# A change to a kernel

A Trainium2 kernel in raw Bass. Each change is traced through the code before it is run; then its result is given, and at the end why.

## The inputs

From the reference program:

~~~python
kernel_name = 'mk_dlrm_tower_d1_rec_r8_c3a659'
~~~

The reference program's inputs, by name, type and shape:

~~~text
dense_ctx: float32 [2048, 16]
ids: int32 [2048, 39]
tbl_0: float32 [1000, 16]
tbl_1: float32 [1250, 16]
tbl_2: float32 [12500, 16]
tbl_3: float32 [12500, 16]
tbl_4: float32 [125000, 16]
tbl_5: float32 [125000, 16]
tbl_6: float32 [1000, 16]
tbl_7: float32 [1000, 16]
tbl_8: float32 [1000, 16]
tbl_9: float32 [125000, 16]
tbl_10: float32 [125000, 16]
tbl_11: float32 [1250, 16]
tbl_12: float32 [1000, 16]
tbl_13: float32 [12500, 16]
tbl_14: float32 [1250, 16]
tbl_15: float32 [1250, 16]
tbl_16: float32 [12500, 16]
tbl_17: float32 [1000, 16]
tbl_18: float32 [1250, 16]
tbl_19: float32 [125000, 16]
tbl_20: float32 [1250, 16]
tbl_21: float32 [1000, 16]
tbl_22: float32 [125000, 16]
tbl_23: float32 [1000, 16]
tbl_24: float32 [125000, 16]
tbl_25: float32 [1000, 16]
tbl_26: float32 [1250, 16]
tbl_27: float32 [1000, 16]
tbl_28: float32 [1250, 16]
tbl_29: float32 [1250, 16]
tbl_30: float32 [1000, 16]
tbl_31: float32 [12500, 16]
tbl_32: float32 [125000, 16]
tbl_33: float32 [1250, 16]
tbl_34: float32 [125000, 16]
tbl_35: float32 [1250, 16]
tbl_36: float32 [1250, 16]
tbl_37: float32 [1000, 16]
tbl_38: float32 [1250, 16]
W_top1: float32 [272, 512]
b_top1: float32 [512]
W_top2: float32 [512, 256]
b_top2: float32 [256]
W_top3: float32 [256, 1]
L0_rec_W0: float32 [1521, 128]
L0_rec_W1: float32 [4992, 128]
~~~

## The kernel

This version passes the check below.

~~~python
import numpy as np
import concourse.bass as bass
from concourse import mybir
from contextlib import ExitStack
F32, BF16, I32 = mybir.dt.float32, mybir.dt.bfloat16, mybir.dt.int32
ACT, ALU = mybir.ActivationFunctionType, mybir.AluOpType
BATCH, FIELDS, DIM = 2048, 39, 16
OUT = 128
DENSE, HID1, HID2 = 16, 512, 256
P = 128
TILE = 128
SUPER = 256
CHUNK = 32
COLS = CHUNK * DIM
N_SUPER = BATCH // SUPER
CHUNKS = SUPER // CHUNK
TILE_CHUNKS = TILE // CHUNK
PARTS = 3
ROWS = PARTS * FIELDS
SHIFTS = FIELDS // 2 + 1
GROUPS = -(-SHIFTS // PARTS)
LAST_ROWS = (SHIFTS - PARTS * (GROUPS - 1)) * FIELDS
SUBS = COLS // P
SUB_SAMPLES = P // DIM
MOMENTS = FIELDS + 1
TURN = DIM // 2
Z_BUFS = 4
SPLIT_AT, TURN_AT = 2, (2, 3)
GATHERED = FIELDS * 16
CONST_COLS = (GROUPS + 1) * ROWS
def group_rows(g):
    return ROWS if g < GROUPS - 1 else LAST_ROWS
def tower(nc, dense_t, ids, tables, pair_w, w1, w_top1a, w_top1b, b_top1, w_top2, b_top2, w_top3,
          select_const, ident_const, mask_const, out):
    ctx = ExitStack()
    with ctx:
        def sb(name, shape, dt=F32):
            return ctx.enter_context(nc.sbuf_tensor(name, shape, dt))
        def sem(name):
            return ctx.enter_context(nc.semaphore(name))
        pair_raw = sb("pair_raw", [ROWS, GROUPS, 2, OUT])
        w0_sb = sb("w0_sb", [ROWS, GROUPS, OUT])
        w1_sb = sb("w1_sb", [OUT, FIELDS, OUT])
        top1a_sb = sb("top1a_sb", [P, 2, HID1])
        top1b_sb = sb("top1b_sb", [DENSE, HID1])
        top2_sb = sb("top2_sb", [P, HID1 // P, HID2])
        top3_sb = sb("top3_sb", [P, HID2 // P])
        bias1_sb = sb("bias1_sb", [P, HID1 // P])
        bias2_sb = sb("bias2_sb", [P, HID2 // P])
        dense_sb = sb("dense_sb", [DENSE, BATCH])
        select_raw = sb("select_raw", [ROWS, CONST_COLS])
        select_sb = sb("select_sb", [ROWS, CONST_COLS], BF16)
        ident_raw = sb("ident_raw", [P, P])
        ident_sb = sb("ident_sb", [P, P], BF16)
        mask_sb = sb("mask_sb", [P, SUB_SAMPLES])
        idx_sb = sb("idx_sb", [P, 2, FIELDS], I32)
        emb = sb("emb", [P, 2, FIELDS * DIM])
        rest = sb("rest", [P, FIELDS * DIM])
        parts = sb("parts", [P, PARTS, FIELDS * DIM], BF16)
        cols = sb("cols", [ROWS, 2, TILE * DIM], BF16)
        base = sb("base", [ROWS, 2, COLS])
        pairs = sb("pairs", [ROWS, Z_BUFS, COLS])
        x1_sb = sb("x1_sb", [P, 2, SUBS * OUT])
        diag = sb("diag", [P, 2, SUBS, SUB_SAMPLES, MOMENTS])
        moments = sb("moments", [OUT, MOMENTS, SUPER])
        res_sb = sb("res_sb", [P, 2, SUPER])
        hid1_sb = sb("hid1_sb", [P, HID1 // P, SUPER])
        hid2_sb = sb("hid2_sb", [P, HID2 // P, SUPER])
        y_sb = sb("y_sb", [1, SUPER])
        shift_ps = [ctx.enter_context(nc.psum_tensor(f"shift_ps{i}", [P, COLS], F32)) for i in range(2)]
        x1_ps = [ctx.enter_context(nc.psum_tensor(f"x1_ps{i}", [P, SUBS * OUT], F32)) for i in range(2)]
        mom_ps = [ctx.enter_context(nc.psum_tensor(f"mom_ps{i}", [P, 512], F32)) for i in range(2)]
        misc_ps = ctx.enter_context(nc.psum_tensor("misc_ps", [P, 512], F32))
        top_ps = ctx.enter_context(nc.psum_tensor("top_ps", [P, 2, SUPER], F32))
        turn_ps = misc_ps[:, :].bitcast(BF16).rearrange("p (d b) -> p d b", b=TILE)
        MOM = SUB_SAMPLES * MOMENTS
        idx_loaded = [sem(f"idx_loaded{t}") for t in range(2)]
        gathered = [sem(f"gathered{t}") for t in range(2)]
        sel_loaded, pair_loaded, w1_loaded, top_loaded = (
            sem("sel_loaded"), sem("pair_loaded"), sem("w1_loaded"), sem("top_loaded"))
        const_ready, ones_ready, w0_ready = sem("const_ready"), sem("ones_ready"), sem("w0_ready")
        high_done, rest_done, middle_done, split_done = (
            sem("high_done"), sem("rest_done"), sem("middle_done"), sem("split_done"))
        turned, cols_done = sem("turned"), sem("cols_done")
        base_sel, base_done = sem("base_sel"), sem("base_done")
        shift_sel, pairs_done, pairs_used = sem("shift_sel"), sem("pairs_done"), sem("pairs_used")
        x1_done = sem("x1_done")
        diag_sel, diag_done = sem("diag_sel"), sem("diag_done")
        mom_sum, mom_done = sem("mom_sum"), sem("mom_done")
        cin2_sum, res_done = sem("cin2_sum"), sem("res_done")
        hid1_sum, hid1_done = sem("hid1_sum"), sem("hid1_done")
        hid2_sum, hid2_done = sem("hid2_sum"), sem("hid2_done")
        y_sum, y_done, y_stored = sem("y_sum"), sem("y_done"), sem("y_stored")
        def at_least(eng, semaphore, value):
            if not isinstance(value, int) or value > 0:
                eng.wait_ge(semaphore, value)
        def over_superblocks(eng, one):
            one(0)
            with eng.Fori(1, N_SUPER - 1) as sb_i:
                one(sb_i)
            one(N_SUPER - 1)
        def is_last(s):
            return isinstance(s, int) and s == N_SUPER - 1
        block = ctx.enter_context(nc.Block())
        @block.sync
        def _(sp):
            def load_indices(s, t):
                sp.dma_start(idx_sb[:, t, :], ids[bass.ds((2 * s + t) * TILE, TILE), :]).then_inc(
                    idx_loaded[t], 16)
            load_indices(0, 0)
            sp.dma_start(select_raw[:, :], select_const).then_inc(sel_loaded, 16)
            sp.dma_start(ident_raw[:, :], ident_const).then_inc(sel_loaded, 16)
            sp.dma_start(mask_sb[:, :], mask_const).then_inc(sel_loaded, 16)
            load_indices(0, 1)
            sp.dma_start(pair_raw[:, :, :, :], pair_w).then_inc(pair_loaded, 16)
            sp.dma_start(w1_sb[:, :, :], w1).then_inc(w1_loaded, 16)
            for dst, src in ((top1a_sb, w_top1a), (top1b_sb, w_top1b), (top2_sb, w_top2),
                             (top3_sb, w_top3), (bias1_sb, b_top1), (bias2_sb, b_top2),
                             (dense_sb, dense_t)):
                sp.dma_start(dst.ap(), src).then_inc(top_loaded, 16)
            def store_y(s):
                at_least(sp, y_done, s + 1)
                sp.dma_start(out[bass.ds(s * SUPER, SUPER), :].rearrange("b o -> o b"),
                             y_sb[:, :]).then_inc(y_stored, 16)
            def superblock(s):
                if not is_last(s):
                    for t in range(2):
                        at_least(sp, gathered[t], GATHERED * (s + 1))
                        load_indices(s + 1, t)
                if not (isinstance(s, int) and s == 0):
                    store_y(s - 1)
            over_superblocks(sp, superblock)
            store_y(N_SUPER - 1)
            sp.wait_ge(y_stored, 16 * N_SUPER)
        @block.gpsimd
        def _(pool):
            nc.gpsimd.memset(diag[:, 0], 0.0).then_inc(ones_ready, 1)
            nc.gpsimd.memset(diag[:, 1], 0.0).then_inc(ones_ready, 1)
            def superblock(s):
                for t in range(2):
                    for f in range(FIELDS):
                        pool.indirect_dma_start(
                            out=emb[:, t, f * DIM:(f + 1) * DIM], out_offset=None, in_=tables[f],
                            in_offset=bass.IndirectOffsetOnAxis(ap=idx_sb[:, t, f:f + 1], axis=0),
                        ).then_inc(gathered[t], 16)
                if not is_last(s):
                    pool.wait_ge(idx_loaded[0], 16 * (s + 2))
                    pool.wait_ge(idx_loaded[1], 16 * (s + 2))
                    pool.wait_ge(rest_done, 2 * (s + 1))
            pool.wait_ge(idx_loaded[0], 16)
            pool.wait_ge(idx_loaded[1], 16)
            over_superblocks(pool, superblock)
        @block.scalar
        def _(act):
            act.wait_ge(sel_loaded, 48)
            nc.scalar.copy(select_sb[:, :], select_raw[:, :]).then_inc(const_ready, 1)
            nc.scalar.copy(ident_sb[:, :], ident_raw[:, :]).then_inc(const_ready, 1)
            def high_part(s, t):
                act.wait_ge(gathered[t], GATHERED * (s + 1))
                at_least(act, turned, 2 * (2 * s + t))
                nc.scalar.copy(parts[:, 0, :], emb[:, t, :]).then_inc(high_done, 1)
            def middle_part(s, t):
                act.wait_ge(rest_done, 2 * s + t + 1)
                nc.scalar.copy(parts[:, 1, :], rest[:, :]).then_inc(middle_done, 1)
            def store_cols(s, t, half):
                act.wait_ge(turned, 2 * (2 * s + t) + half + 1)
                dst = cols[:, t, :].rearrange("p (b d) -> p b d", d=DIM)[:, :, half * TURN:(half + 1) * TURN]
                nc.scalar.copy(dst, turn_ps[:ROWS].rearrange("p d b -> p b d")).then_inc(cols_done, 1)
            def store_base(c, k):
                act.wait_ge(base_sel, c + 1)
                at_least(act, pairs_done, GROUPS * (c - 1))
                nc.scalar.copy(base[:, k % 2, :], misc_ps[:ROWS, :]).then_inc(base_done, 1)
            def store_x1(c, k):
                act.wait_ge(pairs_used, GROUPS * (c + 1))
                at_least(act, mom_sum, SUBS * (c - 1))
                nc.scalar.copy(x1_sb[:, k % 2, :], x1_ps[k % 2][:, :]).then_inc(x1_done, 1)
            def store_moments(c, k, j):
                act.wait_ge(mom_sum, SUBS * c + j + 1)
                first = (k * SUBS + j) * SUB_SAMPLES
                nc.scalar.copy(moments[:, :, first:first + SUB_SAMPLES],
                               mom_ps[j % 2][:, :MOM].rearrange("p (b m) -> p m b", m=MOMENTS)).then_inc(mom_done, 1)
            def store_results(s):
                act.wait_ge(cin2_sum, s + 1)
                act.wait_ge(mom_done, SUBS * CHUNKS * (s + 1))
                nc.scalar.copy(res_sb[:, 0, :], moments[:, FIELDS, :]).then_inc(res_done, 1)
                nc.scalar.copy(res_sb[:, 1, :], top_ps[:, 0, :]).then_inc(res_done, 1)
            def hidden1(s, half):
                act.wait_ge(hid1_sum, 2 * s + half + 1)
                for j in range(2):
                    o = 2 * half + j
                    nc.scalar.activation(hid1_sb[:, o, :], top_ps[:, j, :], ACT.Relu,
                                         bias=bias1_sb[:, o:o + 1]).then_inc(hid1_done, 1)
            def hidden2(s):
                act.wait_ge(hid2_sum, s + 1)
                for j in range(HID2 // P):
                    nc.scalar.activation(hid2_sb[:, j, :], top_ps[:, j, :], ACT.Relu,
                                         bias=bias2_sb[:, j:j + 1]).then_inc(hid2_done, 1)
            def store_result(s):
                act.wait_ge(y_sum, s + 1)
                at_least(act, y_stored, 16 * s)
                nc.scalar.copy(y_sb[:, :], top_ps[0:1, 0, :]).then_inc(y_done, 1)
            TOP_STEPS = [store_results, lambda s: hidden1(s, 0), lambda s: hidden1(s, 1), hidden2, store_result]
            def superblock(s):
                first = isinstance(s, int) and s == 0
                for k in range(CHUNKS):
                    c = CHUNKS * s + k
                    before = not (first and k == 0)
                    after = not (is_last(s) and k == CHUNKS - 1)
                    split = k % TILE_CHUNKS == SPLIT_AT and not (is_last(s) and k // TILE_CHUNKS)
                    turn = k % TILE_CHUNKS in TURN_AT and not (is_last(s) and k // TILE_CHUNKS)
                    t = (k // TILE_CHUNKS + 1) % 2
                    s_t = s if t else s + 1
                    k1 = (k - 1) % CHUNKS
                    if before:
                        store_x1(c - 1, k1)
                        store_moments(c - 1, k1, 0)
                    if turn and k % TILE_CHUNKS == TURN_AT[1]:
                        store_cols(s_t, t, 1)
                    if after:
                        store_base(c + 1, k + 1)
                    if split:
                        high_part(s_t, t)
                    if before:
                        store_moments(c - 1, k1, 1)
                    if split:
                        middle_part(s_t, t)
                    if before:
                        store_moments(c - 1, k1, 2)
                        store_moments(c - 1, k1, 3)
                    if turn and k % TILE_CHUNKS == TURN_AT[0]:
                        store_cols(s_t, t, 0)
                    if not first and k < len(TOP_STEPS):
                        TOP_STEPS[k](s - 1)
            high_part(0, 0)
            middle_part(0, 0)
            store_cols(0, 0, 0)
            store_cols(0, 0, 1)
            store_base(0, 0)
            act.wait_ge(top_loaded, 7 * 16)
            over_superblocks(act, superblock)
            c = N_SUPER * CHUNKS - 1
            store_x1(c, CHUNKS - 1)
            for j in range(SUBS):
                store_moments(c, CHUNKS - 1, j)
            for step in TOP_STEPS:
                step(N_SUPER - 1)
        @block.vector
        def _(dve):
            def rest_part(s, t):
                dve.wait_ge(high_done, 2 * s + t + 1)
                nc.vector.tensor_tensor(rest[:, :], emb[:, t, :], parts[:, 0, :], ALU.subtract).then_inc(rest_done, 1)
            def low_part(s, t):
                dve.wait_ge(middle_done, 2 * s + t + 1)
                nc.vector.tensor_tensor(parts[:, 2, :], rest[:, :], parts[:, 1, :], ALU.subtract).then_inc(split_done, 1)
            def multiply(c, k, g):
                n, nk = GROUPS * c + g, GROUPS * k + g
                if g == 0:
                    dve.wait_ge(base_done, c + 1)
                dve.wait_ge(shift_sel, n + 1)
                at_least(dve, pairs_used, n + 1 - Z_BUFS)
                r = group_rows(g)
                nc.vector.tensor_tensor(pairs[:r, nk % Z_BUFS, :], base[:r, k % 2, :], shift_ps[nk % 2][:r, :],
                                        ALU.mult).then_inc(pairs_done, 1)
            def fill_diagonal(c, k):
                dve.wait_ge(diag_sel, c + 1)
                at_least(dve, mom_sum, SUBS * (c - 1))
                fields = misc_ps[:, :SUBS * FIELDS].rearrange("p (j m) -> p j m", m=FIELDS)
                shape = [P, SUBS, SUB_SAMPLES, FIELDS]
                nc.vector.tensor_tensor(
                    diag[:, k % 2, :, :, 0:FIELDS], fields.unsqueeze(2).to_broadcast(shape),
                    mask_sb[:, :].unsqueeze(1).unsqueeze(3).to_broadcast(shape), ALU.mult,
                ).then_inc(diag_done, 1)
            dve.wait_ge(ones_ready, 2)
            dve.wait_ge(sel_loaded, 48)
            for b in range(2):
                nc.vector.tensor_copy(diag[:, b, :, :, FIELDS],
                                      mask_sb[:, :].unsqueeze(1).to_broadcast([P, SUBS, SUB_SAMPLES])).then_inc(ones_ready, 1)
            dve.wait_ge(pair_loaded, 16)
            nc.vector.tensor_tensor(w0_sb[:, :, :], pair_raw[:, :, 0, :], pair_raw[:, :, 1, :], ALU.add).then_inc(w0_ready, 1)
            rest_part(0, 0)
            low_part(0, 0)
            def superblock(s):
                for k in range(CHUNKS):
                    c = CHUNKS * s + k
                    split = k % TILE_CHUNKS == SPLIT_AT and not (is_last(s) and k // TILE_CHUNKS)
                    t = (k // TILE_CHUNKS + 1) % 2
                    s_t = s if t else s + 1
                    for g in range(GROUPS):
                        multiply(c, k, g)
                        if split and g == 3:
                            rest_part(s_t, t)
                        if split and g == 5:
                            low_part(s_t, t)
                    fill_diagonal(c, k)
            over_superblocks(dve, superblock)
        @block.tensor
        def _(pe):
            mm = nc.tensor.matmul
            def turn(s, t, half):
                pe.wait_ge(split_done, 2 * s + t + 1)
                by_dim = parts[:, :, :].rearrange("p a (m d) -> p d (a m)", d=DIM)
                for i in range(TURN):
                    last = nc.tensor.transpose(turn_ps[:ROWS, i, :], by_dim[:, half * TURN + i, :], ident_sb[:, :])
                last.then_inc(turned, 1)
            def column_range(k):
                first = k % TILE_CHUNKS * COLS
                return cols[:, k // TILE_CHUNKS % 2, first:first + COLS]
            def select_base(c, k):
                mm(misc_ps[:ROWS, :], select_sb[:, GROUPS * ROWS:], column_range(k),
                   start=True, stop=True).then_inc(base_sel, 1)
            def select_shift(k, g):
                r = group_rows(g)
                mm(shift_ps[(GROUPS * k + g) % 2][:r, :], select_sb[:, g * ROWS:g * ROWS + r], column_range(k),
                   start=True, stop=True).then_inc(shift_sel, 1)
            def select_diagonal(k):
                for j in range(SUBS):
                    last = mm(misc_ps[:, j * FIELDS:(j + 1) * FIELDS], column_range(k)[:, j * P:(j + 1) * P],
                              select_sb[:, GROUPS * ROWS:GROUPS * ROWS + FIELDS], start=True, stop=True)
                last.then_inc(diag_sel, 1)
            def cin1(c, k, g):
                r = group_rows(g)
                if g == 0:
                    at_least(pe, x1_done, c - 1)
                for j in range(SUBS):
                    last = mm(x1_ps[k % 2][:, j * OUT:(j + 1) * OUT],
                              pairs[:r, (GROUPS * k + g) % Z_BUFS, j * P:(j + 1) * P], w0_sb[:r, g, :],
                              start=(g == 0 and j == 0), stop=(g == GROUPS - 1), skip_group_check=True)
                last.then_inc(pairs_used, 1)
            def sum_moments(c, k, j):
                if j == 0:
                    pe.wait_ge(x1_done, c + 1)
                    pe.wait_ge(diag_done, c + 1)
                at_least(pe, mom_done, SUBS * c + j - 1)
                mm(mom_ps[j % 2][:, :MOM], x1_sb[:, k % 2, j * OUT:(j + 1) * OUT], diag[:, k % 2, j, :, :],
                   start=True, stop=True).then_inc(mom_sum, 1)
            def cin2(s):
                pe.wait_ge(mom_done, SUBS * CHUNKS * (s + 1))
                at_least(pe, y_done, s)
                for m in range(FIELDS):
                    last = mm(top_ps[:, 0, :], w1_sb[:, m, :], moments[:, m, :], start=(m == 0), stop=(m == FIELDS - 1))
                last.then_inc(cin2_sum, 1)
            def hidden1(s, half):
                if half:
                    pe.wait_ge(hid1_done, 4 * s + 2)
                else:
                    pe.wait_ge(res_done, 2 * (s + 1))
                for j in range(2):
                    o = (2 * half + j) * P
                    for i in range(2):
                        mm(top_ps[:, j, :], top1a_sb[:, i, o:o + P], res_sb[:, i, :], start=(i == 0), stop=False)
                    last = mm(top_ps[:, j, :], top1b_sb[:, o:o + P], dense_sb[:, bass.ds(s * SUPER, SUPER)],
                              start=False, stop=True)
                last.then_inc(hid1_sum, 1)
            def hidden2(s):
                pe.wait_ge(hid1_done, 4 * (s + 1))
                for j in range(HID2 // P):
                    for i in range(HID1 // P):
                        last = mm(top_ps[:, j, :], top2_sb[:, i, j * P:(j + 1) * P], hid1_sb[:, i, :],
                                  start=(i == 0), stop=(i == HID1 // P - 1))
                last.then_inc(hid2_sum, 1)
            def result(s):
                pe.wait_ge(hid2_done, 2 * (s + 1))
                for i in range(HID2 // P):
                    last = mm(top_ps[0:1, 0, :], top3_sb[:, i:i + 1], hid2_sb[:, i, :],
                              start=(i == 0), stop=(i == HID2 // P - 1))
                last.then_inc(y_sum, 1)
            TOP_STEPS = [cin2, lambda s: hidden1(s, 0), lambda s: hidden1(s, 1), hidden2, result]
            pe.wait_ge(const_ready, 2)
            turn(0, 0, 0)
            pe.wait_ge(cols_done, 1)
            turn(0, 0, 1)
            pe.wait_ge(cols_done, 2)
            select_base(0, 0)
            select_shift(0, 0)
            select_shift(0, 1)
            pe.wait_ge(w0_ready, 1)
            pe.wait_ge(ones_ready, 4)
            pe.wait_ge(w1_loaded, 16)
            pe.wait_ge(top_loaded, 7 * 16)
            def superblock(s):
                first = isinstance(s, int) and s == 0
                for k in range(CHUNKS):
                    c = CHUNKS * s + k
                    before = not (first and k == 0)
                    after = not (is_last(s) and k == CHUNKS - 1)
                    turning = k % TILE_CHUNKS in TURN_AT and not (is_last(s) and k // TILE_CHUNKS)
                    t = (k // TILE_CHUNKS + 1) % 2
                    s_t = s if t else s + 1
                    for g in range(GROUPS):
                        pe.wait_ge(pairs_done, GROUPS * c + g + 1)
                        ahead = GROUPS * k + g + 2
                        if after or g + 2 < GROUPS:
                            select_shift(ahead // GROUPS, ahead % GROUPS)
                        cin1(c, k, g)
                        if g == 1 and turning and k % TILE_CHUNKS == TURN_AT[1]:
                            pe.wait_ge(diag_done, c)
                            pe.wait_ge(cols_done, 2 * (2 * s_t + t) + 1)
                            turn(s_t, t, 1)
                        if g == 2 and after:
                            at_least(pe, diag_done, c)
                            pe.wait_ge(cols_done, 2 * (2 * s + (k + 1) // TILE_CHUNKS + 1))
                            select_base(c + 1, k + 1)
                        if 1 <= g <= SUBS and before:
                            sum_moments(c - 1, (k - 1) % CHUNKS, g - 1)
                        if g == 4:
                            pe.wait_ge(base_done, c + (2 if after else 1))
                            select_diagonal(k)
                        if g == GROUPS - 1 and turning and k % TILE_CHUNKS == TURN_AT[0]:
                            pe.wait_ge(diag_done, c + 1)
                            turn(s_t, t, 0)
                    if not first and k < len(TOP_STEPS):
                        TOP_STEPS[k](s - 1)
            over_superblocks(pe, superblock)
            c = N_SUPER * CHUNKS - 1
            for j in range(SUBS):
                sum_moments(c, CHUNKS - 1, j)
            for step in TOP_STEPS:
                step(N_SUPER - 1)
def select_constant():
    part_field = np.arange(ROWS) % FIELDS
    blocks = []
    for g in range(GROUPS + 1):
        shift, m = np.divmod(np.arange(ROWS), FIELDS)
        wanted = (m + PARTS * g + shift) % FIELDS if g < GROUPS else m
        blocks.append(part_field[:, None] == wanted[None, :])
    return np.concatenate(blocks, axis=1).astype(np.float32)
def pair_rows():
    shift, m = np.divmod(np.arange(ROWS), FIELDS)
    s = shift[:, None] + PARTS * np.arange(GROUPS)[None, :]
    n = (m[:, None] + s) % FIELDS
    return m[:, None] * FIELDS + n, n * FIELDS + m[:, None], s
def kernel(**inputs):
    import concourse.bacc as bacc
    from concourse.bass_utils import run_bass_kernel_spmd
    a = {k: np.ascontiguousarray(v) for k, v in inputs.items()}
    w0, rows = a["L0_rec_W0"], pair_rows()
    pair_w = np.stack([w0[rows[0]], w0[rows[1]]], axis=2)
    pair_w[rows[2] == 0, 1] = 0
    pair_w[rows[2] >= SHIFTS] = 0
    arrays = {
        "dense_t": a["dense_ctx"].T,
        "ids": a["ids"],
        **{f"tbl_{f}": a[f"tbl_{f}"] for f in range(FIELDS)},
        "pair_w": pair_w,
        "w1": a["L0_rec_W1"].reshape(FIELDS, OUT, OUT).transpose(1, 0, 2),
        "w_top1a": a["W_top1"][:2 * P].reshape(2, P, HID1).transpose(1, 0, 2),
        "w_top1b": a["W_top1"][2 * P:],
        "b_top1": a["b_top1"].reshape(HID1 // P, P).T,
        "w_top2": a["W_top2"].reshape(HID1 // P, P, HID2).transpose(1, 0, 2),
        "b_top2": a["b_top2"].reshape(HID2 // P, P).T,
        "w_top3": a["W_top3"][:, 0].reshape(HID2 // P, P).T,
        "select_const": select_constant(),
        "ident_const": np.eye(P, dtype=np.float32),
        "mask_const": (np.arange(P)[:, None] // DIM == np.arange(SUB_SAMPLES)).astype(np.float32),
    }
    arrays = {f"in_{k}": np.ascontiguousarray(v) for k, v in arrays.items()}
    nc = bacc.Bacc("TRN2", target_bir_lowering=False, num_devices=1)
    ap = {k[3:]: nc.dram_tensor(k, v.shape, mybir.dt.from_np(v.dtype), kind="ExternalInput").ap()
          for k, v in arrays.items()}
    out = nc.dram_tensor("out_y", (BATCH, 1), F32, kind="ExternalOutput").ap()
    tower(nc, ap["dense_t"], ap["ids"], [ap[f"tbl_{f}"] for f in range(FIELDS)], ap["pair_w"], ap["w1"],
          ap["w_top1a"], ap["w_top1b"], ap["b_top1"], ap["w_top2"], ap["b_top2"], ap["w_top3"],
          ap["select_const"], ap["ident_const"], ap["mask_const"], out)
    r = run_bass_kernel_spmd(nc, [arrays], core_ids=[0])
    return r.results[0]["out_y"]
~~~

## The check

Each version is built for the chip and then run in the instruction-level simulator with its race detector on. The run must end, and the outputs must be finite and agree with the reference within bounds. A version can fail by a data race, a semaphore race, a deadlock, NaN or inf, wrong values, a read of memory that it has not written, or a refusal by the build. The simulator fills memory that was never written with NaN and refuses most reads of bytes that still belong to an earlier tile.

## Change 1, to the kernel above

~~~diff
--- before.py
+++ after.py
@@ -17,17 +17,32 @@
 TILE_CHUNKS = TILE // CHUNK
 PARTS = 3
 ROWS = PARTS * FIELDS
-SHIFTS = FIELDS // 2 + 1
-GROUPS = -(-SHIFTS // PARTS)
-LAST_ROWS = (SHIFTS - PARTS * (GROUPS - 1)) * FIELDS
+ROTATIONS = ((0, 1, 6, 31, 0), (0, 2, 12, 23, 13), (0, 3, 7, 22))
+SLOTS = 5
+SLOT_DMAS = [16 * sum(u < len(r) for r in ROTATIONS) for u in range(SLOTS)]
+SLOT_PAIRS = ((0, 1), (0, 2), (1, 2), (0, 3), (1, 3), (2, 3), (0, 4))
+GROUPS = len(SLOT_PAIRS)
+LAST_ROWS = 2 * FIELDS
 SUBS = COLS // P
 SUB_SAMPLES = P // DIM
 MOMENTS = FIELDS + 1
 TURN = DIM // 2
 Z_BUFS = 4
-SPLIT_AT, TURN_AT = 2, (2, 3)
 GATHERED = FIELDS * 16
-CONST_COLS = (GROUPS + 1) * ROWS
+def split_chunk(k, start):
+    return k % TILE_CHUNKS == (2 if start and k < TILE_CHUNKS else 1)
+def shared_uses(k, start, last):
+    at = k % TILE_CHUNKS
+    if start and k < TILE_CHUNKS:
+        uses = {2: [(0, "base"), (2, "diag")], 3: [(0, "turn0"), (2, "turn1"), (4, "base"), (5, "diag")]}.get(at)
+    else:
+        uses = {2: [(0, "base"), (2, "diag"), (4, "turn0"), (6, "turn1")], 3: [(1, "base"), (3, "diag")]}.get(at)
+    uses = uses or [(0, "base"), (2, "diag")]
+    if last and k == CHUNKS - 1:
+        uses = [u for u in uses if u[1] != "base"]
+    if last and k >= TILE_CHUNKS:
+        uses = [u for u in uses if "turn" not in u[1]]
+    return uses
 def group_rows(g):
     return ROWS if g < GROUPS - 1 else LAST_ROWS
 def tower(nc, dense_t, ids, tables, pair_w, w1, w_top1a, w_top1b, b_top1, w_top2, b_top2, w_top3,
@@ -48,17 +63,18 @@
         bias1_sb = sb("bias1_sb", [P, HID1 // P])
         bias2_sb = sb("bias2_sb", [P, HID2 // P])
         dense_sb = sb("dense_sb", [DENSE, BATCH])
-        select_raw = sb("select_raw", [ROWS, CONST_COLS])
-        select_sb = sb("select_sb", [ROWS, CONST_COLS], BF16)
+        select_raw = sb("select_raw", [ROWS, ROWS])
+        select_sb = sb("select_sb", [ROWS, ROWS], BF16)
         ident_raw = sb("ident_raw", [P, P])
         ident_sb = sb("ident_sb", [P, P], BF16)
         mask_sb = sb("mask_sb", [P, SUB_SAMPLES])
-        idx_sb = sb("idx_sb", [P, 2, FIELDS], I32)
-        emb = sb("emb", [P, 2, FIELDS * DIM])
+        ids_sb = sb("ids_sb", [P, 2 * N_SUPER + 2, FIELDS], I32)
+        idx_sb = sb("idx_sb", [P, 2, 2, FIELDS], I32)
+        emb = sb("emb", [P, 2, 2, FIELDS * DIM])
         rest = sb("rest", [P, FIELDS * DIM])
         parts = sb("parts", [P, PARTS, FIELDS * DIM], BF16)
         cols = sb("cols", [ROWS, 2, TILE * DIM], BF16)
-        base = sb("base", [ROWS, 2, COLS])
+        slots = sb("slots", [ROWS, 2, SLOTS, COLS])
         pairs = sb("pairs", [ROWS, Z_BUFS, COLS])
         x1_sb = sb("x1_sb", [P, 2, SUBS * OUT])
         diag = sb("diag", [P, 2, SUBS, SUB_SAMPLES, MOMENTS])
@@ -67,23 +83,25 @@
         hid1_sb = sb("hid1_sb", [P, HID1 // P, SUPER])
         hid2_sb = sb("hid2_sb", [P, HID2 // P, SUPER])
         y_sb = sb("y_sb", [1, SUPER])
-        shift_ps = [ctx.enter_context(nc.psum_tensor(f"shift_ps{i}", [P, COLS], F32)) for i in range(2)]
+        waited = sb("waited", [1, 1])
         x1_ps = [ctx.enter_context(nc.psum_tensor(f"x1_ps{i}", [P, SUBS * OUT], F32)) for i in range(2)]
         mom_ps = [ctx.enter_context(nc.psum_tensor(f"mom_ps{i}", [P, 512], F32)) for i in range(2)]
         misc_ps = ctx.enter_context(nc.psum_tensor("misc_ps", [P, 512], F32))
         top_ps = ctx.enter_context(nc.psum_tensor("top_ps", [P, 2, SUPER], F32))
         turn_ps = misc_ps[:, :].bitcast(BF16).rearrange("p (d b) -> p d b", b=TILE)
         MOM = SUB_SAMPLES * MOMENTS
-        idx_loaded = [sem(f"idx_loaded{t}") for t in range(2)]
+        ids_loaded, idx_ready = sem("ids_loaded"), sem("idx_ready")
         gathered = [sem(f"gathered{t}") for t in range(2)]
         sel_loaded, pair_loaded, w1_loaded, top_loaded = (
             sem("sel_loaded"), sem("pair_loaded"), sem("w1_loaded"), sem("top_loaded"))
+        waited_ready = sem("waited_ready")
         const_ready, ones_ready, w0_ready = sem("const_ready"), sem("ones_ready"), sem("w0_ready")
         high_done, rest_done, middle_done, split_done = (
             sem("high_done"), sem("rest_done"), sem("middle_done"), sem("split_done"))
         turned, cols_done = sem("turned"), sem("cols_done")
         base_sel, base_done = sem("base_sel"), sem("base_done")
-        shift_sel, pairs_done, pairs_used = sem("shift_sel"), sem("pairs_done"), sem("pairs_used")
+        slot_loaded = [[sem(f"slot_loaded{b}_{u}") for u in range(SLOTS)] for b in range(2)]
+        pairs_done, pairs_used = sem("pairs_done"), sem("pairs_used")
         x1_done = sem("x1_done")
         diag_sel, diag_done = sem("diag_sel"), sem("diag_done")
         mom_sum, mom_done = sem("mom_sum"), sem("mom_done")
@@ -104,14 +122,19 @@
         block = ctx.enter_context(nc.Block())
         @block.sync
         def _(sp):
-            def load_indices(s, t):
-                sp.dma_start(idx_sb[:, t, :], ids[bass.ds((2 * s + t) * TILE, TILE), :]).then_inc(
-                    idx_loaded[t], 16)
-            load_indices(0, 0)
+            def rotate(c, k):
+                sp.wait_ge(base_done, c + 1)
+                b = k % 2
+                for u in range(1, SLOTS):
+                    for j in range(PARTS):
+                        if u < len(ROTATIONS[j]):
+                            r = ROTATIONS[j][u]
+                            sp.dma_start(slots[j * FIELDS:(j + 1) * FIELDS, b, u, :],
+                                         slots[r:r + FIELDS, b, 0, :]).then_inc(slot_loaded[b][u], 16)
+            sp.dma_start(ids_sb[:, :, :], ids).then_inc(ids_loaded, 16)
             sp.dma_start(select_raw[:, :], select_const).then_inc(sel_loaded, 16)
             sp.dma_start(ident_raw[:, :], ident_const).then_inc(sel_loaded, 16)
             sp.dma_start(mask_sb[:, :], mask_const).then_inc(sel_loaded, 16)
-            load_indices(0, 1)
             sp.dma_start(pair_raw[:, :, :, :], pair_w).then_inc(pair_loaded, 16)
             sp.dma_start(w1_sb[:, :, :], w1).then_inc(w1_loaded, 16)
             for dst, src in ((top1a_sb, w_top1a), (top1b_sb, w_top1b), (top2_sb, w_top2),
@@ -122,13 +145,14 @@
                 at_least(sp, y_done, s + 1)
                 sp.dma_start(out[bass.ds(s * SUPER, SUPER), :].rearrange("b o -> o b"),
                              y_sb[:, :]).then_inc(y_stored, 16)
+            rotate(0, 0)
             def superblock(s):
-                if not is_last(s):
-                    for t in range(2):
-                        at_least(sp, gathered[t], GATHERED * (s + 1))
-                        load_indices(s + 1, t)
-                if not (isinstance(s, int) and s == 0):
-                    store_y(s - 1)
+                start = isinstance(s, int) and s == 0
+                for k in range(CHUNKS):
+                    if not (is_last(s) and k == CHUNKS - 1):
+                        rotate(CHUNKS * s + k + 1, (k + 1) % CHUNKS)
+                    if k == 5 and not start:
+                        store_y(s - 1)
             over_superblocks(sp, superblock)
             store_y(N_SUPER - 1)
             sp.wait_ge(y_stored, 16 * N_SUPER)
@@ -136,20 +160,30 @@
         def _(pool):
             nc.gpsimd.memset(diag[:, 0], 0.0).then_inc(ones_ready, 1)
             nc.gpsimd.memset(diag[:, 1], 0.0).then_inc(ones_ready, 1)
-            def superblock(s):
+            def superblock(s, b):
                 for t in range(2):
                     for f in range(FIELDS):
                         pool.indirect_dma_start(
-                            out=emb[:, t, f * DIM:(f + 1) * DIM], out_offset=None, in_=tables[f],
-                            in_offset=bass.IndirectOffsetOnAxis(ap=idx_sb[:, t, f:f + 1], axis=0),
+                            out=emb[:, b, t, f * DIM:(f + 1) * DIM], out_offset=None, in_=tables[f],
+                            in_offset=bass.IndirectOffsetOnAxis(ap=idx_sb[:, b, t, f:f + 1], axis=0),
                         ).then_inc(gathered[t], 16)
-                if not is_last(s):
-                    pool.wait_ge(idx_loaded[0], 16 * (s + 2))
-                    pool.wait_ge(idx_loaded[1], 16 * (s + 2))
-                    pool.wait_ge(rest_done, 2 * (s + 1))
-            pool.wait_ge(idx_loaded[0], 16)
-            pool.wait_ge(idx_loaded[1], 16)
-            over_superblocks(pool, superblock)
+            def before_next(s):
+                for t in range(2):
+                    pool.wait_ge(gathered[t], GATHERED * (s + 1))
+                pool.wait_ge(idx_ready, s + 2)
+                at_least(pool, rest_done, 2 * s)
+                nc.gpsimd.tensor_tensor(waited[:, :], waited[:, :], waited[:, :], ALU.add)
+            nc.gpsimd.memset(waited[:, :], 0.0).then_inc(waited_ready, 1)
+            pool.wait_ge(waited_ready, 1)
+            pool.wait_ge(idx_ready, 1)
+            superblock(0, 0)
+            before_next(0)
+            with pool.Fori(0, N_SUPER // 2 - 1) as pair:
+                superblock(2 * pair + 1, 1)
+                before_next(2 * pair + 1)
+                superblock(2 * pair + 2, 0)
+                before_next(2 * pair + 2)
+            superblock(N_SUPER - 1, 1)
         @block.scalar
         def _(act):
             act.wait_ge(sel_loaded, 48)
@@ -158,7 +192,7 @@
             def high_part(s, t):
                 act.wait_ge(gathered[t], GATHERED * (s + 1))
                 at_least(act, turned, 2 * (2 * s + t))
-                nc.scalar.copy(parts[:, 0, :], emb[:, t, :]).then_inc(high_done, 1)
+                nc.scalar.copy(parts[:, 0, :], emb[:, s % 2, t, :]).then_inc(high_done, 1)
             def middle_part(s, t):
                 act.wait_ge(rest_done, 2 * s + t + 1)
                 nc.scalar.copy(parts[:, 1, :], rest[:, :]).then_inc(middle_done, 1)
@@ -169,7 +203,7 @@
             def store_base(c, k):
                 act.wait_ge(base_sel, c + 1)
                 at_least(act, pairs_done, GROUPS * (c - 1))
-                nc.scalar.copy(base[:, k % 2, :], misc_ps[:ROWS, :]).then_inc(base_done, 1)
+                nc.scalar.copy(slots[:, k % 2, 0, :], misc_ps[:ROWS, :]).then_inc(base_done, 1)
             def store_x1(c, k):
                 act.wait_ge(pairs_used, GROUPS * (c + 1))
                 at_least(act, mom_sum, SUBS * (c - 1))
@@ -205,30 +239,25 @@
                 for k in range(CHUNKS):
                     c = CHUNKS * s + k
                     before = not (first and k == 0)
-                    after = not (is_last(s) and k == CHUNKS - 1)
-                    split = k % TILE_CHUNKS == SPLIT_AT and not (is_last(s) and k // TILE_CHUNKS)
-                    turn = k % TILE_CHUNKS in TURN_AT and not (is_last(s) and k // TILE_CHUNKS)
+                    split = split_chunk(k, first) and not (is_last(s) and k >= TILE_CHUNKS)
                     t = (k // TILE_CHUNKS + 1) % 2
                     s_t = s if t else s + 1
+                    uses = dict(shared_uses(k, first, is_last(s)))
                     k1 = (k - 1) % CHUNKS
                     if before:
                         store_x1(c - 1, k1)
-                        store_moments(c - 1, k1, 0)
-                    if turn and k % TILE_CHUNKS == TURN_AT[1]:
-                        store_cols(s_t, t, 1)
-                    if after:
-                        store_base(c + 1, k + 1)
-                    if split:
-                        high_part(s_t, t)
-                    if before:
-                        store_moments(c - 1, k1, 1)
-                    if split:
-                        middle_part(s_t, t)
-                    if before:
-                        store_moments(c - 1, k1, 2)
-                        store_moments(c - 1, k1, 3)
-                    if turn and k % TILE_CHUNKS == TURN_AT[0]:
-                        store_cols(s_t, t, 0)
+                    for g in range(GROUPS):
+                        use = uses.get(g)
+                        if use == "base":
+                            store_base(c + 1, k + 1)
+                        elif use in ("turn0", "turn1"):
+                            store_cols(s_t, t, int(use[-1]))
+                        if 1 <= g <= SUBS and before:
+                            store_moments(c - 1, k1, g - 1)
+                        if split and g == 4:
+                            high_part(s_t, t)
+                        if split and g == 6:
+                            middle_part(s_t, t)
                     if not first and k < len(TOP_STEPS):
                         TOP_STEPS[k](s - 1)
             high_part(0, 0)
@@ -248,18 +277,21 @@
         def _(dve):
             def rest_part(s, t):
                 dve.wait_ge(high_done, 2 * s + t + 1)
-                nc.vector.tensor_tensor(rest[:, :], emb[:, t, :], parts[:, 0, :], ALU.subtract).then_inc(rest_done, 1)
+                nc.vector.tensor_tensor(rest[:, :], emb[:, s % 2, t, :], parts[:, 0, :], ALU.subtract).then_inc(rest_done, 1)
             def low_part(s, t):
                 dve.wait_ge(middle_done, 2 * s + t + 1)
                 nc.vector.tensor_tensor(parts[:, 2, :], rest[:, :], parts[:, 1, :], ALU.subtract).then_inc(split_done, 1)
-            def multiply(c, k, g):
+            def multiply(s, k, g):
+                c = CHUNKS * s + k
                 n, nk = GROUPS * c + g, GROUPS * k + g
+                a, b = SLOT_PAIRS[g]
                 if g == 0:
                     dve.wait_ge(base_done, c + 1)
-                dve.wait_ge(shift_sel, n + 1)
+                if a == 0:
+                    dve.wait_ge(slot_loaded[k % 2][b], SLOT_DMAS[b] * (CHUNKS // 2 * s + k // 2 + 1))
                 at_least(dve, pairs_used, n + 1 - Z_BUFS)
                 r = group_rows(g)
-                nc.vector.tensor_tensor(pairs[:r, nk % Z_BUFS, :], base[:r, k % 2, :], shift_ps[nk % 2][:r, :],
+                nc.vector.tensor_tensor(pairs[:r, nk % Z_BUFS, :], slots[:r, k % 2, a, :], slots[:r, k % 2, b, :],
                                         ALU.mult).then_inc(pairs_done, 1)
             def fill_diagonal(c, k):
                 dve.wait_ge(diag_sel, c + 1)
@@ -270,6 +302,11 @@
                     diag[:, k % 2, :, :, 0:FIELDS], fields.unsqueeze(2).to_broadcast(shape),
                     mask_sb[:, :].unsqueeze(1).unsqueeze(3).to_broadcast(shape), ALU.mult,
                 ).then_inc(diag_done, 1)
+            def take_indices(s, b):
+                nc.vector.tensor_copy(idx_sb[:, b], ids_sb[:, bass.ds(2 * s, 2), :]).then_inc(idx_ready, 1)
+            dve.wait_ge(ids_loaded, 16)
+            take_indices(0, 0)
+            take_indices(1, 1)
             dve.wait_ge(ones_ready, 2)
             dve.wait_ge(sel_loaded, 48)
             for b in range(2):
@@ -280,18 +317,21 @@
             rest_part(0, 0)
             low_part(0, 0)
             def superblock(s):
+                first = isinstance(s, int) and s == 0
                 for k in range(CHUNKS):
-                    c = CHUNKS * s + k
-                    split = k % TILE_CHUNKS == SPLIT_AT and not (is_last(s) and k // TILE_CHUNKS)
+                    split = split_chunk(k, first) and not (is_last(s) and k >= TILE_CHUNKS)
                     t = (k // TILE_CHUNKS + 1) % 2
                     s_t = s if t else s + 1
                     for g in range(GROUPS):
-                        multiply(c, k, g)
-                        if split and g == 3:
-                            rest_part(s_t, t)
-                        if split and g == 5:
-                            low_part(s_t, t)
-                    fill_diagonal(c, k)
+                        multiply(s, k, g)
+                    fill_diagonal(CHUNKS * s + k, k)
+                    if split:
+                        rest_part(s_t, t)
+                        low_part(s_t, t)
+                    if k == 3 and not is_last(s):
+                        for tile in range(2):
+                            dve.wait_ge(gathered[tile], GATHERED * (s + 1))
+                        take_indices(s + 2, s % 2)
             over_superblocks(dve, superblock)
         @block.tensor
         def _(pe):
@@ -306,16 +346,12 @@
                 first = k % TILE_CHUNKS * COLS
                 return cols[:, k // TILE_CHUNKS % 2, first:first + COLS]
             def select_base(c, k):
-                mm(misc_ps[:ROWS, :], select_sb[:, GROUPS * ROWS:], column_range(k),
+                mm(misc_ps[:ROWS, :], select_sb[:, :], column_range(k),
                    start=True, stop=True).then_inc(base_sel, 1)
-            def select_shift(k, g):
-                r = group_rows(g)
-                mm(shift_ps[(GROUPS * k + g) % 2][:r, :], select_sb[:, g * ROWS:g * ROWS + r], column_range(k),
-                   start=True, stop=True).then_inc(shift_sel, 1)
             def select_diagonal(k):
                 for j in range(SUBS):
                     last = mm(misc_ps[:, j * FIELDS:(j + 1) * FIELDS], column_range(k)[:, j * P:(j + 1) * P],
-                              select_sb[:, GROUPS * ROWS:GROUPS * ROWS + FIELDS], start=True, stop=True)
+                              select_sb[:, 0:FIELDS], start=True, stop=True)
                 last.then_inc(diag_sel, 1)
             def cin1(c, k, g):
                 r = group_rows(g)
@@ -371,43 +407,49 @@
             turn(0, 0, 1)
             pe.wait_ge(cols_done, 2)
             select_base(0, 0)
-            select_shift(0, 0)
-            select_shift(0, 1)
             pe.wait_ge(w0_ready, 1)
             pe.wait_ge(ones_ready, 4)
             pe.wait_ge(w1_loaded, 16)
             pe.wait_ge(top_loaded, 7 * 16)
+            def shared_use(s, k, use):
+                first, last = isinstance(s, int) and s == 0, is_last(s)
+                uses = [u for _, u in shared_uses(k, first, last)]
+                c, t = CHUNKS * s + k, (k // TILE_CHUNKS + 1) % 2
+                s_t = s if t else s + 1
+                if use != uses[0]:
+                    prior, kp = uses[uses.index(use) - 1], k
+                elif first and k == 0:
+                    prior, kp = "base", -1
+                else:
+                    prior, kp = shared_uses((k - 1) % CHUNKS, first, False)[-1][1], k - 1
+                if prior == "base":
+                    pe.wait_ge(base_done, c - k + kp + 2)
+                elif prior == "diag":
+                    pe.wait_ge(diag_done, c - k + kp + 1)
+                else:
+                    tiles = 2 * s + k // TILE_CHUNKS + (1 if kp // TILE_CHUNKS == k // TILE_CHUNKS else 0)
+                    pe.wait_ge(cols_done, 2 * tiles + int(prior[-1]) + 1)
+                if use == "base":
+                    if (k + 1) % TILE_CHUNKS == 0:
+                        pe.wait_ge(cols_done, 2 * (2 * s + (k + 1) // TILE_CHUNKS + 1))
+                    select_base(c + 1, (k + 1) % CHUNKS)
+                elif use == "diag":
+                    select_diagonal(k)
+                else:
+                    turn(s_t, t, int(use[-1]))
             def superblock(s):
                 first = isinstance(s, int) and s == 0
                 for k in range(CHUNKS):
                     c = CHUNKS * s + k
                     before = not (first and k == 0)
-                    after = not (is_last(s) and k == CHUNKS - 1)
-                    turning = k % TILE_CHUNKS in TURN_AT and not (is_last(s) and k // TILE_CHUNKS)
-                    t = (k // TILE_CHUNKS + 1) % 2
-                    s_t = s if t else s + 1
+                    uses = dict(shared_uses(k, first, is_last(s)))
                     for g in range(GROUPS):
+                        if g in uses:
+                            shared_use(s, k, uses[g])
                         pe.wait_ge(pairs_done, GROUPS * c + g + 1)
-                        ahead = GROUPS * k + g + 2
-                        if after or g + 2 < GROUPS:
-                            select_shift(ahead // GROUPS, ahead % GROUPS)
                         cin1(c, k, g)
-                        if g == 1 and turning and k % TILE_CHUNKS == TURN_AT[1]:
-                            pe.wait_ge(diag_done, c)
-                            pe.wait_ge(cols_done, 2 * (2 * s_t + t) + 1)
-                            turn(s_t, t, 1)
-                        if g == 2 and after:
-                            at_least(pe, diag_done, c)
-                            pe.wait_ge(cols_done, 2 * (2 * s + (k + 1) // TILE_CHUNKS + 1))
-                            select_base(c + 1, k + 1)
                         if 1 <= g <= SUBS and before:
                             sum_moments(c - 1, (k - 1) % CHUNKS, g - 1)
-                        if g == 4:
-                            pe.wait_ge(base_done, c + (2 if after else 1))
-                            select_diagonal(k)
-                        if g == GROUPS - 1 and turning and k % TILE_CHUNKS == TURN_AT[0]:
-                            pe.wait_ge(diag_done, c + 1)
-                            turn(s_t, t, 0)
                     if not first and k < len(TOP_STEPS):
                         TOP_STEPS[k](s - 1)
             over_superblocks(pe, superblock)
@@ -417,29 +459,25 @@
             for step in TOP_STEPS:
                 step(N_SUPER - 1)
 def select_constant():
-    part_field = np.arange(ROWS) % FIELDS
-    blocks = []
-    for g in range(GROUPS + 1):
-        shift, m = np.divmod(np.arange(ROWS), FIELDS)
-        wanted = (m + PARTS * g + shift) % FIELDS if g < GROUPS else m
-        blocks.append(part_field[:, None] == wanted[None, :])
-    return np.concatenate(blocks, axis=1).astype(np.float32)
+    rows = np.arange(ROWS) % FIELDS
+    return (rows[:, None] == rows[None, :]).astype(np.float32)
 def pair_rows():
-    shift, m = np.divmod(np.arange(ROWS), FIELDS)
-    s = shift[:, None] + PARTS * np.arange(GROUPS)[None, :]
-    n = (m[:, None] + s) % FIELDS
-    return m[:, None] * FIELDS + n, n * FIELDS + m[:, None], s
+    j, m = np.divmod(np.arange(ROWS), FIELDS)
+    turn = np.array([[r[u] if u < len(r) else -1 for u in range(SLOTS)] for r in ROTATIONS])
+    a, b = np.array(SLOT_PAIRS).T
+    x, y = ((m[:, None] + turn[j][:, i]) % FIELDS for i in (a, b))
+    return x * FIELDS + y, y * FIELDS + x, x == y, (turn[j][:, a] < 0) | (turn[j][:, b] < 0)
 def kernel(**inputs):
     import concourse.bacc as bacc
     from concourse.bass_utils import run_bass_kernel_spmd
     a = {k: np.ascontiguousarray(v) for k, v in inputs.items()}
     w0, rows = a["L0_rec_W0"], pair_rows()
     pair_w = np.stack([w0[rows[0]], w0[rows[1]]], axis=2)
-    pair_w[rows[2] == 0, 1] = 0
-    pair_w[rows[2] >= SHIFTS] = 0
+    pair_w[rows[2], 1] = 0
+    pair_w[rows[3]] = 0
     arrays = {
         "dense_t": a["dense_ctx"].T,
-        "ids": a["ids"],
+        "ids": np.pad(a["ids"], ((0, SUPER), (0, 0))).reshape(-1, TILE, FIELDS).transpose(1, 0, 2),
         **{f"tbl_{f}": a[f"tbl_{f}"] for f in range(FIELDS)},
         "pair_w": pair_w,
         "w1": a["L0_rec_W1"].reshape(FIELDS, OUT, OUT).transpose(1, 0, 2),
~~~

### Trace

1. The diff, in order.
 - Constants: `ROTATIONS`, `SLOT_PAIRS`, `SLOT_DMAS` replace shifts; `shared_uses` schedules the single bank `misc_ps`.
 - Buffers: `base` becomes `slots` [117,2,5,512]; `emb` and `idx_sb` gain a buffer dim; `ids_sb` and `waited` are new; `select_*` shrink; `shift_ps` goes.
 - Semaphores: `ids_loaded`, `idx_ready`, `waited_ready`, `slot_loaded[2][5]` in; `idx_loaded`, `shift_sel` out.
 - SP: `rotate` DMAs within `slots`; `store_y` moves to k == 5.
 - Pool: alternating buffers, `before_next`.
 - ACT, DVE: `split_chunk`, slot waits, `take_indices`.
 - PE: `shared_use` replaces the hand-placed uses of `misc_ps`.
 - Host: padded `ids`, new weight rows and masks.

2. Do the rotations cover every pair? j=0 (0,1,6,31,0) gives distances 1,6,5,8,9,14,0. j=1 (0,2,12,23,13) gives 2,12,10,16,18,11,13. j=2 (0,3,7,22) gives 3,7,4,17,19,15. Together they are 0 to 19, each once. The x == y mask zeroes the duplicate weight of distance 0. Group 6 uses 78 rows, exactly the rows that slot 4 receives. The arithmetic is sound.

3. Do the rotate reads stay inside? The largest r is 31, so rows 31..69 of 117, holding fields (m+31)%39. Partitions move through dim 0 on both sides, as the Trainium skill's SBUF page demands. In bounds.

4. Can a slot be overwritten early? `rotate(c)` waits for `base_done` c+1. `store_base(c)` waited for `pairs_done` 7(c-1), so every multiply of chunk c-2 is complete. Those multiplies waited for slots 1 to 4 of the same buffer at full counts: 48, 48, 48, 32 times (4s + k//2 + 1). Chunk 0 gives 48, chunk 2 gives 96, chunk 63 gives 48·32 = 1536. Three DMAs share one semaphore, but only their full sum is awaited, and the next set starts after it. No gap.

5. Indices and gathers. `take_indices(0,0)` and `(1,1)` make `idx_ready` 2; at k == 3 of superblock s it becomes s+3. `before_next(s)` needs s+2 for superblock s+1: available. The rewrite of `idx_sb` buffer s%2 follows `gathered` of s. `emb` buffer (s+1)%2 was last read for s-1, which `rest_done` 2s covers. Pool runs 0, then 1..6 in pairs, then 7 in buffer 1. The last `take_indices` is s=6, reading tiles 16 and 17 of 18, which the host pads. Closed.

6. `waited` is added in place by successive Pool instructions without an increment. Could this be a race on one engine? The same core owns partition 0, and the Pool waits on gathers issued after each add. The Trainium skill's GPSIMD warning concerns partitions written by a different core. How strictly the detector treats it is open; this remains a small doubt.

7. `misc_ps` at the start. Chunk 0: "base" at g=0 with prior "base", kp=-1, waits `base_done` 1, given by `store_base(0, 0)`. "diag" at g=2 waits `base_done` 2. Chunk 1 "base" waits `diag_done` 1. Chunk 3: "turn0" waits `diag_done` 3; "turn1" has prior turn0, tiles = 0+0+1 = 1, so `cols_done` 3; "base" at g=4 waits 4, and its column wait is also 2·2 = 4. ACT issued two for tile 0 and two for tile 1. Matches.

8. A middle trip, k=2, s=3 (c=26). "turn0" at g=4 waits `diag_done` 27 before `cin1` g=4. Does DVE get there? Multiply g=6 needs `pairs_used` 7c+3, and `cin1` of g 0..3 has been issued, so DVE reaches `fill_diagonal`. ACT's `middle_part` in chunk 25 waits only for DVE's `rest_part` after its diagonal. No cycle. "turn0" to "turn1": tiles = 6+0+1 = 7, wait 15; totals up to tile 7 half 0 are 15. Chunk 27 "base" waits 16. Fine.

9. k=6, 7 in a middle superblock, s=3. k=6 turns tile index 8. k=7 "base" has prior `shared_uses(6, first, False)[-1]`, turn1; tiles = 6+1+1 = 8, wait 18. Tile 8 half 1 makes the count exactly 18. Fine.

10. The last superblock, s=7. ACT and PE build uses with `last` true, where `uses = [u for u in uses if "turn" not in u[1]]` drops both turns at k=6. At k=7 "base" is dropped too, leaving [(3, "diag")]. What does "diag" wait for? `use != uses[0]` is false, `first and k == 0` is false, so the line is `prior, kp = shared_uses((k - 1) % CHUNKS, first, False)[-1][1], k - 1`. The literal False, rather than `last`, keeps the turns, so prior = "turn1" and kp = 6.

11. The value: tiles = 2·7 + 7//4 + 1 = 16, and `pe.wait_ge(cols_done, 2 * tiles + int(prior[-1]) + 1)` asks for 2·16+2 = 34. The supply: `store_cols` runs twice for tile 0, four times in each of superblocks 0..6 (28), and twice in superblock 7 (k=2 only), so 2+28+2 = 32. Does anything else increment `cols_done`? Only `store_cols`, and `turned` likewise stops at 32. The wait for 34 can never be met.

12. What stops behind it? PE halts at chunk 63, g=3, before `select_diagonal(7)`. DVE waits at multiply g=6, whose `pairs_used` need is 7·63+3, met by `cin1` 0..2, then stops in `fill_diagonal` on `diag_sel` 64. ACT waits for the third `mom_sum` of chunk 62, and SP for `y_done` 8. None can raise `cols_done`.

13. Space grows by roughly 17 KiB in `slots`, 5 in `emb`, 3 in `ids_sb`, with 5 returned by the select buffers; the total stays well under 208 KiB. PSUM loses two banks. The dynamic `s % 2` index rests on builder support not printed.

14. Weighing: data flow, coverage and buffer reuse hold; the Pool add is only a slight doubt. The wait for 34 against a total of 32 occurs on every schedule in the last chunk. The forecast is a hang near the end of the run.

Verdict before the run: it deadlocks (chance of passing: 3 in 100).

### Result

The version failed with a data race.

~~~text
RaceCondition: Single-core race (core 0)
READ(waited) without proper synchronization with prior op WRITE(waited) which is Pool instruction #87, but this READ is only synchronized with Pool instructions through #7.
Prior Instruction I-635 :  PL TensorTensor wait:S[idx_ready]>=2 out=[dt.float32@waited_set:[[1, 1], [1, 1]]] in=[dt.float32@waited_set:[[1, 1], [1, 1]], dt.float32@waited_set:[[1, 1], [1, 1]]] op=AluOpType.add 
Current Instruction I-891 :  PL TensorTensor wait:S[rest_done]>=R[Pool_tmp_888] out=[dt.float32@waited_set:[[1, 1], [1, 1]]] in=[dt.float32@waited_set:[[1, 1], [1, 1]], dt.float32@waited_set:[[1, 1], [1, 1]]] op=AluOpType.add 
~~~

## Trying a fix

The message sets a READ of `waited` by the add I-891 against the WRITE by the add I-635, Pool instruction #87; the reader is synchronized with Pool only through #7. Each `before_next(s)` adds `waited` to itself, but the add increments nothing. `waited_ready` reaches 1 from the memset alone, so its wait covers no add. The waits on `gathered`, `idx_ready` and `rest_done` report other work, and step 6's program-order argument supplies no completion. This repair signals each add and makes the next wait: after s adds the count is s+1. Keeping the add leaves its waits in place. Separately, steps 10 and 11 hold: in the last superblock `shared_use` names a dropped turn and waits for 34 of 32, so that prior use is mended too.

~~~diff
--- before.py
+++ after.py
@@ -173,5 +173,6 @@
                 pool.wait_ge(idx_ready, s + 2)
                 at_least(pool, rest_done, 2 * s)
-                nc.gpsimd.tensor_tensor(waited[:, :], waited[:, :], waited[:, :], ALU.add)
+                pool.wait_ge(waited_ready, s + 1)
+                nc.gpsimd.tensor_tensor(waited[:, :], waited[:, :], waited[:, :], ALU.add).then_inc(waited_ready, 1)
             nc.gpsimd.memset(waited[:, :], 0.0).then_inc(waited_ready, 1)
             pool.wait_ge(waited_ready, 1)
@@ -422,5 +423,5 @@
                     prior, kp = "base", -1
                 else:
-                    prior, kp = shared_uses((k - 1) % CHUNKS, first, False)[-1][1], k - 1
+                    prior, kp = shared_uses((k - 1) % CHUNKS, first, last and k > 0)[-1][1], k - 1
                 if prior == "base":
                     pe.wait_ge(base_done, c - k + kp + 2)
~~~

The memset and s earlier adds make exactly s+1, so each add starts after the previous one has landed, and the seven adds end at 8. In the last superblock, chunk 63 now takes "diag" as prior and waits for `diag_done` 63, which chunk 62 supplies; k = 0 still looks back at a superblock that was not last. The remaining risk is another race that the early stop hid; the slot, index and gather counts balance when recounted. Chance of passing: 83 in 100.

The patched version passed the check.

The run confirms that the build and the check accept the patched version; it was not run on a chip. The semaphore gives each add a completion that the next add waits for, which cures the reported race, and nothing of the change is given up: the waits and the add stay. The `last and k > 0` hunk was not run alone, so it is argued from the printed counts, not proven.

## Why change 1 failed

The deciding rule comes from the message: a read needs proper synchronization with the prior Pool write, and queue order is not accepted. Before the change Pool's only compute instructions were two memsets, on separate halves of `diag`.

This race objection looks checker only. The Trainium skill's GPSIMD page describes the stale read between different cores; here both adds use partition 0, hence one core, and nothing consumes `waited`.

The trace in hindsight. Step 6 went wrong. It saw the in-place add "without an increment", then left it as "a small doubt", offering as comfort that "the Pool waits on gathers issued after each add". `gathered` counts DMAs, not the add. Looking for any increment attached to the add or to a later Pool compute instruction would have shown that no wait could order it. The same-core argument speaks to the chip, not to the race detector named in the check.

Steps 10 to 12 hold on recounting: the wait is 2·16 + 1 + 1 = 34 and the supply is 2 + 28 + 2 = 32. The failing version did not reach that wait, because the race comes in an early superblock; the hang itself was not run. The patched version removes it with `last and k > 0`. Step 14 ranked this late hang above an earlier race.

Step 13 gives roughly 17 KiB for `slots`; against `base` it is 20480 − 4096 = 16384 bytes.

To carry over. When a change makes a Pool compute instruction read or overwrite bytes that an earlier Pool compute instruction wrote, as in-place scratch does, check that the earlier one, or a Pool compute instruction between the two, has a completion increment and that a wait, direct or through another engine, carries it to the later one, or that an explicit drain stands between the two. This check does not accept queue order in its place. A certain hang in the last superblock ranks behind a race in the first ones.
